# Two residual graph-convolution layers with layer norms over eight graphs

A Trainium2 kernel in raw Bass, and a series of changes to it. Each change is traced through the code, then its result is given.

The kernel handles eight graphs, seven in the loop of `over_graphs` and the last after it, with each engine running its own instruction stream, ordered against the others by semaphores alone. Per graph the tensor engine fills PSUM tiles stage by stage (`"S1"`, `"TA"`, `"S2"`, `"P"`, `"TH"`, `"Q"`, `"S3"`, `"S4"`, `"TX"`, `"V"`, `"L"`), and the scalar and vector engines empty them. Each bank has a `bank_full` and a `bank_empty` semaphore, and `full`, `emptied` and `free` turn a tile's turn on its bank into a threshold. The 0/1 incidence matrices are multiplied by operands split into high and low parts, and the pool computes the low parts in `x_lo` and the residual in `xres`, the vector engine the low parts in `m_lo`. The sync engine loads `x_in`, `w_row` and `raw` for the next graph and stores `xres`, and several buffers, such as `yv` and `unread` inside `HT`, share bytes.

## The reference

~~~python
import numpy as np
import jax
import jax.numpy as jnp
def _softmax(x, axis=-1):
    return jax.nn.softmax(x, axis=axis)
def _gelu(x):
    return jax.nn.gelu(x, approximate=True)
def _silu(x):
    return jax.nn.silu(x)
def _sigmoid(x):
    return jax.nn.sigmoid(x)
def _layernorm(x, axis=-1, eps=1e-05):
    m = jnp.mean(x, axis=axis, keepdims=True)
    v = jnp.var(x, axis=axis, keepdims=True)
    return (x - m) / jnp.sqrt(v + eps)
def _scatter_add(tgt, idx, src, axis=0):
    return tgt.at[idx].add(src)
def _segment_sum(src, seg, n):
    return jax.ops.segment_sum(src, seg, n)
kernel_name = 'mk_adj_resnorm_d2_adj_r2_625ab3'
def setup_inputs(seed: int=0):
    np.random.seed(seed)
    _w = jnp.asarray
    def _rec_inputs():
        import jax
        import jax.numpy as jnp
        _gk = jax.random.key(seed)
        x = 7.22e-05 + 1 * jax.random.normal(jax.random.fold_in(_gk, 1), (8, 1024, 256), jnp.float32)
        _a = jax.random.bernoulli(jax.random.fold_in(_gk, 2), 0.015625, (8, 1024, 1024))
        _a = jnp.logical_or(_a, jnp.swapaxes(_a, -1, -2))
        _a = jnp.logical_or(_a, jnp.eye(1024, dtype=bool))
        _af = _a.astype(jnp.float32)
        _af = _af * jax.random.uniform(jax.random.fold_in(_gk, 3), (8, 1024, 1024), jnp.float32, 0.05, 1)
        adj = _af
        return (x, adj)
    x, adj = _rec_inputs()
    def _L0_gnn_setup():
        import jax, jax.numpy as jnp
        import numpy as np
        EPS_LN = 1e-05
        def hypergraph_conv(x, adj, W, b):
            N, C, _ = adj.shape
            H = (adj != 0).astype(x.dtype)
            w = adj.reshape(N, -1)[:, :C]
            xw = jnp.einsum('ncd,hd->nch', x, W)
            Dn = jnp.einsum('nce,ne->nc', H, w)
            Dn = jnp.where(Dn > 0, 1.0 / Dn, 0.0)
            Be = H.sum(axis=1)
            Be = jnp.where(Be > 0, 1.0 / Be, 0.0)
            m = Be[:, :, None] * jnp.einsum('nce,nch->neh', H, xw)
            out = Dn[:, :, None] * jnp.einsum('nce,neh->nch', H, m)
            return out + b
        def layer_norm(x, g, b):
            mu = jnp.mean(x, axis=-1, keepdims=True)
            var = jnp.var(x, axis=-1, keepdims=True)
            return (x - mu) * jax.lax.rsqrt(var + EPS_LN) * g + b
        key = jax.random.key(seed)
        ks = jax.random.split(key, 4)
        N, C, Din, Dh, Dout = (16, 512, 256, 512, 256)
        x = jax.random.normal(ks[0], (N, C, Din), dtype=jnp.float32)
        adj = jax.random.uniform(ks[1], (N, C, C), dtype=jnp.float32, minval=0.1, maxval=1.0)
        W1 = jax.random.normal(ks[2], (Dh, Din), dtype=jnp.float32) * (1.0 / np.sqrt(Din))
        b1 = jnp.zeros((Dh,), dtype=jnp.float32)
        gamma = jnp.ones((Dh,), dtype=jnp.float32)
        beta = jnp.zeros((Dh,), dtype=jnp.float32)
        W2 = jax.random.normal(ks[3], (Dout, Dh), dtype=jnp.float32) * (1.0 / np.sqrt(Dh))
        b2 = jnp.zeros((Dout,), dtype=jnp.float32)
        return {'x': x, 'adj': adj, 'W1': W1, 'b1': b1, 'gamma': gamma, 'beta': beta, 'W2': W2, 'b2': b2}
    _L0_gnn_all = _L0_gnn_setup()
    _L0_gnn_in = {k: v for k, v in _L0_gnn_all.items() if k in ('W1', 'b1', 'gamma', 'beta', 'W2', 'b2')}
    del _L0_gnn_all
    def _L1_gnn_setup():
        import jax, jax.numpy as jnp
        import numpy as np
        EPS = 1e-06
        key = jax.random.key(seed)
        k1, k2, k3 = jax.random.split(key, 3)
        B, N, F, O = (8, 2048, 256, 256)
        x = jax.random.normal(k1, (B, N, F), dtype=jnp.float32)
        adj = jax.random.uniform(k2, (B, N, N), dtype=jnp.float32)
        W = jax.random.normal(k3, (O, 2 * F), dtype=jnp.float32) * (1.0 / np.sqrt(2 * F))
        return {'x': x, 'adj': adj, 'W': W}
    _L1_gnn_all = _L1_gnn_setup()
    _L1_gnn_in = {k: v for k, v in _L1_gnn_all.items() if k in ('W',)}
    del _L1_gnn_all
    return {'x': x, 'adj': adj, 'L0_gnn_W1': _L0_gnn_in['W1'], 'L0_gnn_b1': _L0_gnn_in['b1'], 'L0_gnn_gamma': _L0_gnn_in['gamma'], 'L0_gnn_beta': _L0_gnn_in['beta'], 'L0_gnn_W2': _L0_gnn_in['W2'], 'L0_gnn_b2': _L0_gnn_in['b2'], 'L1_gnn_W': _L1_gnn_in['W']}
def reference(x, adj, L0_gnn_W1, L0_gnn_b1, L0_gnn_gamma, L0_gnn_beta, L0_gnn_W2, L0_gnn_b2, L1_gnn_W):
    import jax
    import jax.numpy as jnp
    def _L0_gnn_ref(x, adj, W1, b1, gamma, beta, W2, b2):
        import jax, jax.numpy as jnp
        import numpy as np
        EPS_LN = 1e-05
        def hypergraph_conv(x, adj, W, b):
            N, C, _ = adj.shape
            H = (adj != 0).astype(x.dtype)
            w = adj.reshape(N, -1)[:, :C]
            xw = jnp.einsum('ncd,hd->nch', x, W)
            Dn = jnp.einsum('nce,ne->nc', H, w)
            Dn = jnp.where(Dn > 0, 1.0 / Dn, 0.0)
            Be = H.sum(axis=1)
            Be = jnp.where(Be > 0, 1.0 / Be, 0.0)
            m = Be[:, :, None] * jnp.einsum('nce,nch->neh', H, xw)
            out = Dn[:, :, None] * jnp.einsum('nce,neh->nch', H, m)
            return out + b
        def layer_norm(x, g, b):
            mu = jnp.mean(x, axis=-1, keepdims=True)
            var = jnp.var(x, axis=-1, keepdims=True)
            return (x - mu) * jax.lax.rsqrt(var + EPS_LN) * g + b
        h = jax.nn.relu(hypergraph_conv(x, adj, W1, b1))
        h = layer_norm(h, gamma, beta)
        y = hypergraph_conv(h, adj, W2, b2)
        return y + x
    def _L1_gnn_ref(x, adj, W):
        import jax, jax.numpy as jnp
        import numpy as np
        EPS = 1e-06
        deg = jnp.sum(adj, axis=-1, keepdims=True)
        agg = jnp.einsum('bij,bjf->bif', adj, x) / jnp.maximum(deg, EPS)
        cat = jnp.concatenate([x, agg], axis=2)
        out = jnp.einsum('bnf,of->bno', cat, W)
        return jax.nn.relu(out)
    x = _layernorm(x + _L0_gnn_ref(x, adj, L0_gnn_W1, L0_gnn_b1, L0_gnn_gamma, L0_gnn_beta, L0_gnn_W2, L0_gnn_b2), axis=-1)
    x = _layernorm(x + _L1_gnn_ref(x, adj, L1_gnn_W), axis=-1)
    return x
_drawn_inputs = setup_inputs
def setup_inputs(seed=0):
    import zlib
    import numpy as np
    out = dict(_drawn_inputs(seed))
    spreads = {'L0_gnn_b1': (0.0, 0.1),
     'L0_gnn_gamma': (1.0, 0.2),
     'L0_gnn_beta': (0.0, 0.1),
     'L0_gnn_b2': (0.0, 0.1)}
    factors = {}
    for name, (base, spread) in spreads.items():
        noise = np.random.default_rng([zlib.crc32(name.encode()), seed]).standard_normal(out[name].shape)
        drawn = base * np.exp(spread * noise) if base else spread * noise
        out[name] = jnp.asarray(drawn.astype(out[name].dtype))
    for name, factor in factors.items():
        out[name] = (out[name] * factor).astype(out[name].dtype)
    return out
~~~

## The kernel

This version passes the check below.

~~~python
from contextlib import ExitStack
import concourse.bass as bass
from concourse import mybir
F32 = mybir.dt.float32
F32R = mybir.dt.float32r
BF16 = mybir.dt.bfloat16
ALU = mybir.AluOpType
ACT = mybir.ActivationFunctionType
P = 128
NORM_EPS = 1e-5
DEG_EPS = 1e-6
TINY = 1.1754944e-38
PRODUCT_BANKS = {
    "S1": (0, 1, 2, 3, 4, 5, 0, 1),
    "S2": (2, 3, 4, 5),
    "P": (0, 1, 2, 0, 1, 2, 0, 1),
    "Q": (3, 4, 5, 3, 4, 5, 3, 4),
    "S3": (0, 1, 2, 5, 3, 4, 0, 1),
    "S4": (2, 5, 3, 4, 0, 1, 2, 5),
    "V": (3, 4, 0, 1, 3, 4, 0, 1),
    "L": (2, 5, 3, 4, 0, 1, 4, 5),
}
TRANSPOSE_BANKS = (6, 7)
N_BANKS = 8
GROUP = 4
LAG_T = 2
LAG_Q = 3
H_SLOTS = 3
def graph_net(nc, x, adj, W1, b1, gamma, beta, W2, b2, WL, out):
    B, C, D = x.shape
    DH = W1.shape[0]
    NT = C // P
    ND = D // P
    NH = DH // P
    CH = 512
    NCH = C // CH
    DP = D + 2
    YP = 2 * D + 1
    setup_fills = [1, 0, 0, 0, 0, 0, 3, 3]
    setup_empties = [1, 1, 1, 1, 1, 1, 3, 3]
    bank_of, nth = {}, {}
    fills = [0] * N_BANKS
    turn = [0]
    def add_job(stage, tile):
        if stage in PRODUCT_BANKS:
            bank = PRODUCT_BANKS[stage][tile]
        else:
            bank = TRANSPOSE_BANKS[turn[0] % 2]
            turn[0] += 1
        bank_of[stage, tile] = bank
        nth[stage, tile] = fills[bank]
        fills[bank] += 1
    for e in range(NT):
        add_job("S1", e)
        add_job("TA", 2 * e)
        add_job("TA", 2 * e + 1)
    for j in range(NCH * ND):
        add_job("S2", j)
    for s in range(NT + LAG_Q):
        if s < NT:
            add_job("P", s)
        if 0 <= s - LAG_T < NT:
            add_job("TH", s - LAG_T)
        if 0 <= s - LAG_Q < NT:
            add_job("Q", s - LAG_Q)
    for stage in ("S3", "S4"):
        for e in range(NT):
            add_job(stage, e)
    for i in range(NT + 1):
        if i < NT:
            add_job("TX", i)
        if i > 0:
            add_job("V", i - 1)
    for i in range(NT):
        add_job("L", i)
    ctx = ExitStack()
    with ctx:
        at = [(nc.sbuf_base + 63) // 64 * 64]
        def place(name, shape, dt, offset=None):
            n = 4 if dt != BF16 else 2
            for d in shape[1:]:
                n *= d
            if offset is None:
                offset = at[0]
                at[0] += (n + 63) // 64 * 64
            return nc.alloc_sbuf_tensor_at(name, shape, dt, offset=offset), offset, offset + (n + 63) // 64 * 64
        raw, raw_at, _ = place("raw", [P, NT, C], F32)
        H, _, _ = place("H", [P, NT, C], F32R)
        adjT, adjT_at, _ = place("adjT", [P, NT, C], F32)
        HT, HT_at, _ = place("HT", [P, NT, C], F32R)
        x_hi, _, _ = place("x_hi", [P, NT, DP], F32R)
        x_lo, _, _ = place("x_lo", [P, NT, D], F32R)
        m_hi, _, _ = place("m_hi", [P, NT, D], F32R)
        m_lo, _, _ = place("m_lo", [P, NT, D], F32R)
        x_in, _, _ = place("x_in", [P, NT, D], F32)
        xres, _, _ = place("xres", [P, NT, D], F32)
        w_row, _, _ = place("w_row", [P, C], F32)
        W1T, _, _ = place("W1T", [P, ND, DH], F32)
        gW2T, _, _ = place("gW2T", [P, NH, D], F32)
        WLT, _, _ = place("WLT", [P, ND, 2 * D], F32)
        b1_row, _, _ = place("b1_row", [P, DH], F32)
        b2_row, _, _ = place("b2_row", [P, D], F32)
        bW2_row, _, _ = place("bW2_row", [P, D], F32)
        x1T, _, _ = place("x1T", [P, 2, ND, P], F32)
        q_f32, _, _ = place("q_f32", [P, 2, D], F32)
        o_f32, _, _ = place("o_f32", [P, 2, D], F32)
        ident, _, _ = place("ident", [P, P], F32)
        small, _, _ = place("small", [P, 20, NT], F32)
        zT, _, nxt = place("zT", [P, ND, C], F32, raw_at)
        hrow, _, nxt = place("hrow", [P, H_SLOTS, DH], F32, nxt)
        xnT, _, _ = place("xnT", [P, 2, NH, P], F32, nxt)
        yv, _, nxt = place("yv", [P, NT, YP], F32, HT_at)
        unread, _, _ = place("unread", [P, C], F32, nxt)
        W1n, _, nxt = place("W1n", [P, NH, D], F32, adjT_at)
        W2n, _, nxt = place("W2n", [P, ND, DH], F32, nxt)
        WLn, _, nxt = place("WLn", [P, ND, 2 * D], F32, nxt)
        W2T, _, nxt = place("W2T", [P, NH, D], F32, nxt)
        beta_wide, _, _ = place("beta_wide", [P, NH, P], F32, nxt)
        def col(n):
            return small[:, n, :]
        (dn, dn_pos, dn_safe, dn_inv, rDn, be_safe, rBe, deg_safe, rdeg, std_h, rstd_h, std_1, rstd_1,
         std_o, rstd_o, gb) = (col(n) for n in range(16))
        gamma_c, beta_c, eps_c = gb[:, 0:NH], gb[:, NH:2 * NH], small[:, 16, 0:1]
        stats, _, _ = place("stats", [P, 3, NT, 6], F32)
        mv, _, _ = place("mv", [P, 3, NT, 2], F32)
        assert NT >= 2 * NH and at[0] <= nc.sbuf_usable_end, (at[0], nc.sbuf_usable_end)
        banks = [ctx.enter_context(nc.psum_tensor(f"bank{n}", [P, 512], F32)) for n in range(N_BANKS)]
        def sem(name):
            return ctx.enter_context(nc.semaphore(name))
        bank_full = [sem(f"bank_full{n}") for n in range(N_BANKS)]
        bank_empty = [sem(f"bank_empty{n}") for n in range(N_BANKS)]
        raw_loaded = [sem(f"raw_loaded{n}") for n in range(NT // 2)]
        x_loaded, w_loaded, weights_loaded, rows_loaded = (
            sem(n) for n in ("x_loaded", "w_loaded", "weights_loaded", "rows_loaded"))
        ident_zero, ident_ready, eps_ready, ones_ready, x_split, x_hi_done, xb_part, xb_ready = (
            sem(n) for n in ("ident_zero", "ident_ready", "eps_ready", "ones_ready", "x_split", "x_hi_done",
                             "xb_part", "xb_ready"))
        q_hi_done, q_split, y_ones = (sem(n) for n in ("q_hi_done", "q_split", "y_ones"))
        H_ready, HT_ready, dn_ready, rDn_part, rDn_ready = (
            sem(n) for n in ("H_ready", "HT_ready", "dn_ready", "rDn_part", "rDn_ready"))
        be_done, rBe_ready, m_hi_done = (sem(n) for n in ("be_done", "rBe_ready", "m_hi_done"))
        relu_done = sem("relu_done")
        deg_done, rdeg_done, o_done, sum_done = (sem(n) for n in ("deg_done", "rdeg_done", "o_done", "sum_done"))
        norms = ("h", "1", "o")
        var_done = {n: sem(f"var_done_{n}") for n in norms}
        std_done = {n: sem(f"std_done_{n}") for n in norms}
        rstd_done = {n: sem(f"rstd_done_{n}") for n in norms}
        normed = {n: sem(f"normed_{n}") for n in norms}
        W2T_scaled, beta_wide_done = sem("W2T_scaled"), sem("beta_wide_done")
        out_stored = sem("out_stored")
        def bank(stage, tile):
            return banks[bank_of[stage, tile]]
        def full(stage, tile, b):
            n = bank_of[stage, tile]
            return bank_full[n], b * fills[n] + (setup_fills[n] + nth[stage, tile] + 1)
        def emptied(stage, tile, b):
            n = bank_of[stage, tile]
            return bank_empty[n], b * fills[n] + (setup_empties[n] + nth[stage, tile] + 1)
        def free(stage, tile, b):
            n = bank_of[stage, tile]
            return bank_empty[n], b * fills[n] + (setup_empties[n] + nth[stage, tile])
        def fills_bank(ins, stage, tile):
            ins.then_inc(bank_full[bank_of[stage, tile]], 1)
        def empties_bank(ins, stage, tile):
            ins.then_inc(bank_empty[bank_of[stage, tile]], 1)
        def over_graphs(eng, graph):
            with eng.Fori(0, B - 1) as b:
                graph(b, True)
            graph(B - 1, False)
        block = ctx.enter_context(nc.Block())
        @block.sync
        def _(sp):
            def load_graph(b):
                for j in range(NT // 2):
                    sp.dma_start(raw[:, 2 * j:2 * j + 2, :],
                                 adj[b, 2 * j * P:(2 * j + 2) * P, :].rearrange("(t p) e -> p t e", p=P))\
                      .then_inc(raw_loaded[j], 16)
            def load_x(b):
                sp.dma_start(x_in[:, :, :], x[b, :, :].rearrange("(t p) d -> p t d", p=P)).then_inc(x_loaded, 16)
            def load_w(b):
                sp.dma_start(w_row[:, :], adj[b, 0, :].partition_broadcast(P)).then_inc(w_loaded, 16)
            load_x(0)
            load_w(0)
            load_graph(0)
            def graph(b, more):
                if more:
                    sp.wait_ge(dn_ready, b * NT + NT)
                    load_w(b + 1)
                    sp.wait_ge(xb_ready, b + 1)
                    sp.wait_ge(x_split, b + 1)
                    load_x(b + 1)
                    sp.wait_ge(*full("Q", NT - 1, b))
                    load_graph(b + 1)
                for j in range(NT // 2):
                    sp.wait_ge(normed["o"], b * NT + 2 * j + 2)
                    sp.dma_start(out[b, 2 * j * P:(2 * j + 2) * P, :].rearrange("(t p) d -> p t d", p=P),
                                 xres[:, 2 * j:2 * j + 2, :]).then_inc(out_stored, 16)
            over_graphs(sp, graph)
            sp.wait_ge(out_stored, 16 * (NT // 2) * B)
        @block.gpsimd
        def _(pool):
            nc.gpsimd.memset(ident[:, :], 0.0).then_inc(ident_zero, 1)
            nc.gpsimd.memset(x_hi[:, :, D:DP].bitcast(F32), 1.0).then_inc(ones_ready, 1)
            nc.gpsimd.memset(eps_c, NORM_EPS).then_inc(eps_ready, 1)
            pool.wait_ge(ident_zero, 1)
            nc.gpsimd.affine_select(out=ident[:, :], in_=ident[:, :], compare_op=ALU.not_equal, fill=1.0,
                                    base=0, pattern=[[-1, P]], channel_multiplier=1).then_inc(ident_ready, 1)
            def split_x(b):
                pool.wait_ge(x_hi_done, b + 1)
                nc.gpsimd.tensor_tensor(x_lo[:, :, :], x_in[:, :, :], x_hi[:, :, 0:D].bitcast(F32), ALU.subtract)\
                  .then_inc(x_split, 1)
            split_x(0)
            pool.wait_ge(rows_loaded, 16 * 4)
            def residual(b):
                nc.gpsimd.tensor_tensor(xres[:, :, :], x_in[:, :, :], x_in[:, :, :], ALU.add).then_inc(xb_part, 1)
                pool.wait_ge(xb_part, b + 1)
                nc.gpsimd.tensor_tensor(xres[:, :, :], xres[:, :, :],
                                        b2_row[:, :].unsqueeze(1).to_broadcast([P, NT, D]), ALU.add)\
                  .then_inc(xb_ready, 1)
            residual(0)
            def graph(b, more):
                for i in range(NT):
                    pool.wait_ge(q_hi_done, b * NT + i + 1)
                    nc.gpsimd.tensor_tensor(x_lo[:, i, :], q_f32[:, i % 2, :], x_hi[:, i, 0:D].bitcast(F32),
                                            ALU.subtract).then_inc(q_split, 1)
                if more:
                    split_x(b + 1)
                    pool.wait_ge(out_stored, b * (16 * (NT // 2)) + 16 * (NT // 2))
                    residual(b + 1)
            over_graphs(pool, graph)
        @block.scalar
        def _(act):
            for k in range(1):
                act.dma_start(W1n[:, :, :], W1.rearrange("(t p) d -> p t d", p=P)).then_inc(weights_loaded, 16)
                act.dma_start(W2n[:, :, :], W2.rearrange("(t p) d -> p t d", p=P)).then_inc(weights_loaded, 16)
                act.dma_start(WLn[:, :, :], WL.rearrange("(t p) d -> p t d", p=P)).then_inc(weights_loaded, 16)
                act.dma_start(b1_row[:, :], b1.partition_broadcast(P)).then_inc(rows_loaded, 16)
                act.dma_start(b2_row[:, :], b2.partition_broadcast(P)).then_inc(rows_loaded, 16)
                act.dma_start(gamma_c, gamma.rearrange("(k p) -> p k", p=P), allow_slow_non_contiguous=True).then_inc(rows_loaded, 16)
                act.dma_start(beta_c, beta.rearrange("(k p) -> p k", p=P), allow_slow_non_contiguous=True).then_inc(rows_loaded, 16)
            targets = [W1T[:, d, :] for d in range(ND)] + \
                      [W2T[:, 2 * k:2 * k + 2, :].rearrange("p k o -> p (k o)") for k in range(NH // 2)] + \
                      [WLT[:, d, :] for d in range(ND)]
            for n, target in enumerate(targets):
                tb = TRANSPOSE_BANKS[n % 2]
                act.wait_ge(bank_full[tb], n // 2 + 1)
                nc.scalar.activation(target, banks[tb][:, :], ACT.Copy).then_inc(bank_empty[tb], 1)
            def take_m_hi(stage, e, b, n):
                act.wait_ge(*full(stage, e, b))
                act.wait_ge(rBe_ready, b * NT + (e + 1 if stage == "S1" else NT))
                nc.scalar.activation(m_hi[:, e, :], bank(stage, e)[:, 0:D], ACT.Identity, scale=rBe[:, e:e + 1])\
                  .then_inc(m_hi_done, 1)
            def root(norm, which, std, i, b):
                act.wait_ge(var_done[norm], b * NT + i + 1)
                nc.scalar.activation(std[:, i:i + 1], mv[:, which, i, 1:2], ACT.Sqrt, bias=eps_c)\
                  .then_inc(std_done[norm], 1)
            def split_x_hi(b):
                act.wait_ge(x_loaded, b * 16 + 16)
                nc.scalar.activation(x_hi[:, :, 0:D], x_in[:, :, :], ACT.Copy).then_inc(x_hi_done, 1)
            act.wait_ge(eps_ready, 1)
            split_x_hi(0)
            def graph(b, more):
                for e in range(NT):
                    take_m_hi("S1", e, b, e)
                    for half in range(2):
                        job = 2 * e + half
                        act.wait_ge(*full("TA", job, b))
                        empties_bank(nc.scalar.activation(
                            adjT[:, half * 4:half * 4 + 4, e * P:(e + 1) * P],
                            bank("TA", job)[:, :].rearrange("p (k c) -> p k c", c=P), ACT.Copy), "TA", job)
                for j in range(NCH * ND):
                    ch, d = divmod(j, ND)
                    act.wait_ge(*full("S2", j, b))
                    empties_bank(nc.scalar.activation(zT[:, d, ch * CH:(ch + 1) * CH], bank("S2", j)[:, :],
                                                      ACT.Copy), "S2", j)
                for s in range(NT + LAG_Q):
                    if s < NT:
                        act.wait_ge(*emptied("P", s, b))
                        nc.scalar.activation(hrow[:, s % H_SLOTS, :], hrow[:, s % H_SLOTS, :], ACT.Relu)\
                          .then_inc(relu_done, 1)
                    if 0 <= s - LAG_T < NT:
                        i = s - LAG_T
                        act.wait_ge(*full("TH", i, b))
                        empties_bank(nc.scalar.activation(xnT[:, i % 2, :, :].rearrange("p k c -> p (k c)"),
                                                          bank("TH", i)[:, :], ACT.Copy), "TH", i)
                    if s < NT:
                        root("h", 0, std_h, s, b)
                    if s >= LAG_Q:
                        i = s - LAG_Q
                        act.wait_ge(*emptied("Q", i, b))
                        nc.scalar.activation(x_hi[:, i, 0:D], q_f32[:, i % 2, :], ACT.Copy).then_inc(q_hi_done, 1)
                for e in range(NT):
                    take_m_hi("S3", e, b, NT + e)
                if more:
                    split_x_hi(b + 1)
                for i in range(NT):
                    root("1", 1, std_1, i, b)
                for i in range(NT + 1):
                    if i < NT:
                        act.wait_ge(*full("TX", i, b))
                        empties_bank(nc.scalar.activation(x1T[:, i % 2, :, :].rearrange("p k c -> p (k c)"),
                                                          bank("TX", i)[:, 0:D], ACT.Copy), "TX", i)
                    if i > 0:
                        act.wait_ge(*full("V", i - 1, b))
                        empties_bank(nc.scalar.activation(yv[:, i - 1, 0:2 * D], bank("V", i - 1)[:, :], ACT.Copy),
                                     "V", i - 1)
                for i in range(NT):
                    root("o", 2, std_o, i, b)
            over_graphs(act, graph)
        @block.vector
        def _(dve):
            def build_H(b):
                dve.wait_ge(w_loaded, b * 16 + 16)
                for c in range(NT):
                    dve.wait_ge(raw_loaded[c // 2], b * 16 + 16)
                    nc.vector.tensor_scalar(H[:, c, :], raw[:, c, :], 0.0, None, ALU.not_equal).then_inc(H_ready, 1)
                    if c > 0:
                        dve.wait_ge(dn_ready, b * NT + c)
                    nc.vector.scalar_tensor_tensor(out=unread[:, :], in0=raw[:, c, :], scalar=0.0, in1=w_row[:, :],
                                                   op0=ALU.not_equal, op1=ALU.mult,
                                                   accum_out=dn[:, c:c + 1]).then_inc(dn_ready, 1)
            def moments(norm, which, src, i, b):
                nc.vector.bn_stats(stats[:, which, i, :], src)
                dve.drain()
                nc.vector.bn_aggr(mv[:, which, i, :], stats[:, which, i, :]).then_inc(var_done[norm], 1)
            def normalise(norm, which, rows, std, rstd, i, b):
                dve.wait_ge(std_done[norm], b * NT + i + 1)
                nc.vector.reciprocal(rstd[:, i:i + 1], std[:, i:i + 1]).then_inc(rstd_done[norm], 1)
                dve.wait_ge(rstd_done[norm], b * NT + i + 1)
                nc.vector.tensor_scalar(rows, rows, mv[:, which, i, 0:1], rstd[:, i:i + 1],
                                        ALU.subtract, ALU.mult).then_inc(normed[norm], 1)
            def take_m_lo(stage, e, b, n):
                dve.wait_ge(m_hi_done, b * (2 * NT) + (n + 1))
                empties_bank(nc.vector.scalar_tensor_tensor(
                    out=m_lo[:, e, :], in0=bank(stage, e)[:, 0:D], scalar=rBe[:, e:e + 1],
                    in1=m_hi[:, e, :].bitcast(F32), op0=ALU.mult, op1=ALU.subtract), stage, e)
            def build_HT(c, b):
                dve.wait_ge(*emptied("TA", 2 * c, b))
                dve.wait_ge(*emptied("TA", 2 * c + 1, b))
                nc.vector.tensor_scalar(HT[:, :, c * P:(c + 1) * P], adjT[:, :, c * P:(c + 1) * P], 0.0, None,
                                        ALU.not_equal).then_inc(HT_ready, 1)
            for n in range(1, TRANSPOSE_BANKS[0]):
                nc.vector.memset(banks[n][:, 0:1], 0.0).then_inc(bank_empty[n], 1)
            dve.wait_ge(rows_loaded, 16 * 4)
            for k in range(NH):
                nc.vector.tensor_copy(beta_wide[:, k, :], beta_c[:, k:k + 1].to_broadcast([P, P]))\
                  .then_inc(beta_wide_done, 1)
            for n in range(NH // 2):
                tb = TRANSPOSE_BANKS[(ND + n) % 2]
                dve.wait_ge(bank_empty[tb], (ND + n) // 2 + 1)
                for k in (2 * n, 2 * n + 1):
                    nc.vector.tensor_scalar(gW2T[:, k, :], W2T[:, k, :], gamma_c[:, k:k + 1], None, ALU.mult)\
                      .then_inc(W2T_scaled, 1)
            dve.wait_ge(bank_full[0], 1)
            nc.vector.tensor_copy(bW2_row[:, :], banks[0][:, 0:D]).then_inc(bank_empty[0], 1)
            build_H(0)
            def graph(b, more):
                dve.wait_ge(dn_ready, b * NT + NT)
                nc.vector.tensor_scalar(dn_pos, dn, 0.0, None, ALU.is_gt).then_inc(rDn_part, 1)
                nc.vector.tensor_scalar(dn_safe, dn, TINY, None, ALU.max).then_inc(rDn_part, 1)
                dve.wait_ge(rDn_part, b * 3 + 2)
                nc.vector.reciprocal(dn_inv, dn_safe).then_inc(rDn_part, 1)
                dve.wait_ge(rDn_part, b * 3 + 3)
                nc.vector.tensor_tensor(rDn, dn_inv, dn_pos, ALU.mult).then_inc(rDn_ready, 1)
                for e in range(NT):
                    dve.wait_ge(*full("S1", e, b))
                    nc.vector.tensor_scalar(be_safe[:, e:e + 1], bank("S1", e)[:, D:D + 1], 1.0, None, ALU.max)\
                      .then_inc(be_done, 1)
                    dve.wait_ge(be_done, b * NT + e + 1)
                    nc.vector.reciprocal(rBe[:, e:e + 1], be_safe[:, e:e + 1]).then_inc(rBe_ready, 1)
                    if e > 0:
                        build_HT(e - 1, b)
                    take_m_lo("S1", e, b, e)
                build_HT(NT - 1, b)
                dve.wait_ge(rDn_ready, b + 1)
                for s in range(NT + LAG_Q):
                    if s < NT:
                        dve.wait_ge(*full("P", s, b))
                        empties_bank(nc.vector.scalar_tensor_tensor(
                            out=hrow[:, s % H_SLOTS, :], in0=bank("P", s)[:, :], scalar=rDn[:, s:s + 1],
                            in1=b1_row[:, :], op0=ALU.mult, op1=ALU.add), "P", s)
                    if 0 <= s - 1 < NT:
                        normalise("h", 0, hrow[:, (s - 1) % H_SLOTS, :], std_h, rstd_h, s - 1, b)
                    if s < NT:
                        dve.wait_ge(relu_done, b * NT + s + 1)
                        moments("h", 0, hrow[:, s % H_SLOTS, :], s, b)
                    if s >= LAG_Q:
                        i = s - LAG_Q
                        dve.wait_ge(*full("Q", i, b))
                        if i >= 2:
                            dve.wait_ge(q_split, b * NT + i - 1)
                        empties_bank(nc.vector.tensor_tensor(q_f32[:, i % 2, :], bank("Q", i)[:, 0:D],
                                                             bW2_row[:, :], ALU.add), "Q", i)
                for e in range(NT):
                    take_m_lo("S3", e, b, NT + e)
                dve.wait_ge(xb_ready, b + 1)
                for i in range(NT + 1):
                    if i < NT:
                        dve.wait_ge(*full("S4", i, b))
                        empties_bank(nc.vector.scalar_tensor_tensor(
                            out=xres[:, i, :], in0=bank("S4", i)[:, 0:D], scalar=rDn[:, i:i + 1],
                            in1=xres[:, i, :], op0=ALU.mult, op1=ALU.add), "S4", i)
                        dve.wait_ge(*emptied("S4", i, b))
                        moments("1", 1, xres[:, i, :], i, b)
                    if i > 0:
                        normalise("1", 1, xres[:, i - 1, :], std_1, rstd_1, i - 1, b)
                nc.vector.memset(yv[:, :, 2 * D:YP], 1.0).then_inc(y_ones, 1)
                if more:
                    build_H(b + 1)
                for i in range(NT + 1):
                    if i < NT:
                        dve.wait_ge(*full("L", i, b))
                        nc.vector.tensor_scalar(deg_safe[:, i:i + 1], bank("L", i)[:, D:D + 1], DEG_EPS, None,
                                                ALU.max).then_inc(deg_done, 1)
                        dve.wait_ge(deg_done, b * NT + i + 1)
                        nc.vector.reciprocal(rdeg[:, i:i + 1], deg_safe[:, i:i + 1]).then_inc(rdeg_done, 1)
                        dve.wait_ge(rdeg_done, b * NT + i + 1)
                        empties_bank(nc.vector.scalar_tensor_tensor(
                            out=o_f32[:, i % 2, :], in0=bank("L", i)[:, 0:D], scalar=rdeg[:, i:i + 1],
                            in1=yv[:, i, 0:D], op0=ALU.mult, op1=ALU.add), "L", i)
                        dve.wait_ge(*emptied("L", i, b))
                        nc.vector.scalar_tensor_tensor(out=xres[:, i, :], in0=o_f32[:, i % 2, :], scalar=0.0,
                                                       in1=xres[:, i, :], op0=ALU.max, op1=ALU.add)\
                          .then_inc(sum_done, 1)
                        dve.wait_ge(sum_done, b * NT + i + 1)
                        moments("o", 2, xres[:, i, :], i, b)
                    if i > 0:
                        normalise("o", 2, xres[:, i - 1, :], std_o, rstd_o, i - 1, b)
            over_graphs(dve, graph)
        @block.tensor
        def _(pe):
            mm = nc.tensor.matmul
            pe.wait_ge(ident_ready, 1)
            pe.wait_ge(weights_loaded, 16 * 3)
            fours = [[W1n[:, h, d * P:(d + 1) * P] for h in range(NH)] for d in range(ND)] + \
                    [[W2n[:, o, k * P:(k + 1) * P] for k in (2 * n, 2 * n + 1) for o in range(ND)]
                     for n in range(NH // 2)] + \
                    [[WLn[:, o, (side * ND + d) * P:(side * ND + d + 1) * P] for side in range(2) for o in range(ND)]
                     for d in range(ND)]
            for n, four in enumerate(fours):
                tb = TRANSPOSE_BANKS[n % 2]
                if n >= 2:
                    pe.wait_ge(bank_empty[tb], n // 2)
                for j, src in enumerate(four):
                    last = nc.tensor.transpose(banks[tb][:, j * P:(j + 1) * P], src, ident[:, :])
                last.then_inc(bank_full[tb], 1)
            pe.wait_ge(beta_wide_done, NH)
            for n in range(NH // 2):
                pe.wait_ge(bank_empty[TRANSPOSE_BANKS[(ND + n) % 2]], (ND + n) // 2 + 1)
            for k in range(NH):
                last = mm(banks[0][:, 0:D], beta_wide[:, k, :], W2T[:, k, :], start=(k == 0), stop=(k == NH - 1))
            last.then_inc(bank_full[0], 1)
            pe.wait_ge(W2T_scaled, NH)
            pe.wait_ge(ones_ready, 1)
            def tiled(stage, b, n_cols, ready, parts, operands):
                def one(i, k):
                    for part in range(parts):
                        lhsT, rhs = operands(k, i, part)
                        last = mm(bank(stage, i)[:, 0:n_cols], lhsT, rhs, start=(k == 0 and part == 0),
                                  stop=(k == NT - 1 and part == parts - 1))
                    if k == NT - 1:
                        fills_bank(last, stage, i)
                for k in range(NT):
                    ready(k)
                    for i in range(GROUP):
                        if k == 0:
                            pe.wait_ge(*free(stage, i, b))
                        one(i, k)
                for i in range(GROUP, NT):
                    pe.wait_ge(*free(stage, i, b))
                    for k in range(NT):
                        one(i, k)
            def graph(b, more):
                pe.wait_ge(x_split, b + 1)
                for e in range(NT):
                    pe.wait_ge(*free("S1", e, b))
                    acc = bank("S1", e)
                    for c in range(NT):
                        if e == 0:
                            pe.wait_ge(H_ready, b * NT + c + 1)
                        lhsT = H[:, c, e * P:(e + 1) * P]
                        hi = (acc[:, 0:DP], lhsT, x_hi[:, c, :])
                        lo = (acc[:, 0:D], lhsT, x_lo[:, c, :])
                        for n, args in enumerate((hi, lo) if c < NT - 1 else (lo, hi)):
                            last = mm(*args, start=(c == 0 and n == 0), stop=(c == NT - 1 and n == 1))
                    fills_bank(last, "S1", e)
                    for half in range(2):
                        job = 2 * e + half
                        pe.wait_ge(*free("TA", job, b))
                        for k in range(4):
                            kt = half * 4 + k
                            last = nc.tensor.transpose(bank("TA", job)[:, k * P:(k + 1) * P],
                                                       raw[:, e, kt * P:(kt + 1) * P], ident[:, :])
                        fills_bank(last, "TA", job)
                for ch in range(NCH):
                    pe.wait_ge(HT_ready, b * NT + (ch + 1) * (NT // NCH))
                    for k in range(NT):
                        if ch == 0:
                            pe.wait_ge(*emptied("S1", k, b))
                        for d in range(ND):
                            job = ch * ND + d
                            if k == 0:
                                pe.wait_ge(*free("S2", job, b))
                            for n, m in enumerate((m_hi, m_lo)):
                                last = mm(bank("S2", job)[:, :], m[:, k, d * P:(d + 1) * P],
                                          HT[:, k, ch * CH:(ch + 1) * CH], start=(k == 0 and n == 0),
                                          stop=(k == NT - 1 and n == 1))
                            if k == NT - 1:
                                fills_bank(last, "S2", job)
                for s in range(NT + LAG_Q):
                    if s < NT:
                        pe.wait_ge(*free("P", s, b))
                        if s % (CH // P) == 0:
                            for d in range(ND):
                                pe.wait_ge(*emptied("S2", s // (CH // P) * ND + d, b))
                        for d in range(ND):
                            last = mm(bank("P", s)[:, :], zT[:, d, s * P:(s + 1) * P], W1T[:, d, :],
                                      start=(d == 0), stop=(d == ND - 1))
                        fills_bank(last, "P", s)
                    i = s - LAG_T
                    if 0 <= i < NT:
                        pe.wait_ge(*free("TH", i, b))
                        pe.wait_ge(normed["h"], b * NT + i + 1)
                        for k in range(NH):
                            last = nc.tensor.transpose(bank("TH", i)[:, k * P:(k + 1) * P],
                                                       hrow[:, i % H_SLOTS, k * P:(k + 1) * P], ident[:, :])
                        fills_bank(last, "TH", i)
                    i = s - LAG_Q
                    if 0 <= i < NT:
                        pe.wait_ge(*free("Q", i, b))
                        pe.wait_ge(*emptied("TH", i, b))
                        for k in range(NH):
                            last = mm(bank("Q", i)[:, 0:D], xnT[:, i % 2, k, :], gW2T[:, k, :],
                                      start=(k == 0), stop=(k == NH - 1))
                        fills_bank(last, "Q", i)
                tiled("S3", b, D, lambda c: pe.wait_ge(q_split, b * NT + c + 1), 2,
                      lambda c, e, part: (H[:, c, e * P:(e + 1) * P], (x_hi, x_lo)[part][:, c, 0:D]))
                tiled("S4", b, D, lambda e: pe.wait_ge(*emptied("S3", e, b)), 2,
                      lambda e, i, part: (HT[:, e, i * P:(i + 1) * P], (m_hi, m_lo)[part][:, e, :]))
                for i in range(NT + 1):
                    if i < NT:
                        pe.wait_ge(*free("TX", i, b))
                        pe.wait_ge(normed["1"], b * NT + i + 1)
                        for d in range(ND):
                            last = nc.tensor.transpose(bank("TX", i)[:, d * P:(d + 1) * P],
                                                       xres[:, i, d * P:(d + 1) * P], ident[:, :])
                        fills_bank(last, "TX", i)
                    if i > 0:
                        j = i - 1
                        pe.wait_ge(*free("V", j, b))
                        pe.wait_ge(*emptied("TX", j, b))
                        for d in range(ND):
                            last = mm(bank("V", j)[:, :], x1T[:, j % 2, d, :], WLT[:, d, :],
                                      start=(d == 0), stop=(d == ND - 1))
                        fills_bank(last, "V", j)
                pe.wait_ge(y_ones, b + 1)
                tiled("L", b, D + 1, lambda j: pe.wait_ge(*emptied("V", j, b)), 1,
                      lambda j, i, part: (adjT[:, j, i * P:(i + 1) * P], yv[:, j, D:YP]))
            over_graphs(pe, graph)
_INS = ['x', 'adj', 'L0_gnn_W1', 'L0_gnn_b1', 'L0_gnn_gamma', 'L0_gnn_beta', 'L0_gnn_W2', 'L0_gnn_b2', 'L1_gnn_W']
def kernel(**inputs):
    import numpy as _np
    import concourse.bacc as _bacc
    from concourse import mybir as _mybir
    from concourse.bass_utils import run_bass_kernel_spmd as _run
    nc = _bacc.Bacc("TRN2", target_bir_lowering=False, num_devices=1)
    arrays, args = {}, []
    for name in _INS:
        a = _np.ascontiguousarray(inputs[name])
        arrays[f"in_{name}_dram"] = a
        args.append(nc.dram_tensor(f"in_{name}_dram", a.shape, _mybir.dt.from_np(a.dtype), kind="ExternalInput").ap())
    shape = inputs['x'].shape
    args.append(nc.dram_tensor("out_0_dram", shape, _mybir.dt.from_np(_np.dtype('float32')),
                               kind="ExternalOutput").ap())
    graph_net(nc, *args)
    r = _run(nc, [arrays], core_ids=[0])
    return r.results[0]["out_0_dram"]
~~~

## The check

Each version is built for the chip and then run in the instruction-level simulator with its race detector on. The run must end, and the outputs must be finite and agree with the reference within bounds. A version can fail by a data race (a PSUM bank conflict among them), a semaphore race, a deadlock, NaN or inf, wrong values, a read of memory that it has not written, or a refusal by the build. The simulator fills memory that was never written with NaN and refuses most reads of bytes that still belong to an earlier tile.

## Change 1, to the kernel above

~~~diff
--- before.py
+++ after.py
@@ -37,7 +37,6 @@
     DP = D + 2
     YP = 2 * D + 1
     setup_fills = [1, 0, 0, 0, 0, 0, 3, 3]
-    setup_empties = [1, 1, 1, 1, 1, 1, 3, 3]
     bank_of, nth = {}, {}
     fills = [0] * N_BANKS
     turn = [0]
@@ -155,10 +154,10 @@
             return bank_full[n], b * fills[n] + (setup_fills[n] + nth[stage, tile] + 1)
         def emptied(stage, tile, b):
             n = bank_of[stage, tile]
-            return bank_empty[n], b * fills[n] + (setup_empties[n] + nth[stage, tile] + 1)
+            return bank_empty[n], b * fills[n] + (setup_fills[n] + nth[stage, tile] + 1)
         def free(stage, tile, b):
             n = bank_of[stage, tile]
-            return bank_empty[n], b * fills[n] + (setup_empties[n] + nth[stage, tile])
+            return bank_empty[n], b * fills[n] + (setup_fills[n] + nth[stage, tile])
         def fills_bank(ins, stage, tile):
             ins.then_inc(bank_full[bank_of[stage, tile]], 1)
         def empties_bank(ins, stage, tile):
@@ -211,22 +210,19 @@
                   .then_inc(x_split, 1)
             split_x(0)
             pool.wait_ge(rows_loaded, 16 * 4)
-            def residual(b):
+            def graph(b, more):
+                pool.wait_ge(out_stored, b * (16 * (NT // 2)))
                 nc.gpsimd.tensor_tensor(xres[:, :, :], x_in[:, :, :], x_in[:, :, :], ALU.add).then_inc(xb_part, 1)
                 pool.wait_ge(xb_part, b + 1)
                 nc.gpsimd.tensor_tensor(xres[:, :, :], xres[:, :, :],
                                         b2_row[:, :].unsqueeze(1).to_broadcast([P, NT, D]), ALU.add)\
                   .then_inc(xb_ready, 1)
-            residual(0)
-            def graph(b, more):
                 for i in range(NT):
                     pool.wait_ge(q_hi_done, b * NT + i + 1)
                     nc.gpsimd.tensor_tensor(x_lo[:, i, :], q_f32[:, i % 2, :], x_hi[:, i, 0:D].bitcast(F32),
                                             ALU.subtract).then_inc(q_split, 1)
                 if more:
                     split_x(b + 1)
-                    pool.wait_ge(out_stored, b * (16 * (NT // 2)) + 16 * (NT // 2))
-                    residual(b + 1)
             over_graphs(pool, graph)
         @block.scalar
         def _(act):
@@ -339,8 +335,6 @@
                 dve.wait_ge(*emptied("TA", 2 * c + 1, b))
                 nc.vector.tensor_scalar(HT[:, :, c * P:(c + 1) * P], adjT[:, :, c * P:(c + 1) * P], 0.0, None,
                                         ALU.not_equal).then_inc(HT_ready, 1)
-            for n in range(1, TRANSPOSE_BANKS[0]):
-                nc.vector.memset(banks[n][:, 0:1], 0.0).then_inc(bank_empty[n], 1)
             dve.wait_ge(rows_loaded, 16 * 4)
             for k in range(NH):
                 nc.vector.tensor_copy(beta_wide[:, k, :], beta_c[:, k:k + 1].to_broadcast([P, P]))\
~~~

The change removes `setup_empties` and the setup memsets on banks 1 to 5, bases `emptied` and `free` on `setup_fills`, and moves the residual to the start of the pool's `graph`. Two things are to be checked: whether the `bank_empty` thresholds equal the increments each bank receives, and whether `xres` is rewritten only after the previous graph's stores and before `load_x` replaces `x_in`.

During setup `bank_empty[0]` gets 1, from the copy into `bW2_row`, and banks 6 and 7 get 3 each from the six `targets` copies. Banks 1 to 5 get none once the memsets are gone. That is `setup_fills = [1, 0, 0, 0, 0, 0, 3, 3]`. Each tile of a graph is emptied once, so `b * fills[n]` counts earlier graphs; bank 1 has 11 tiles. `free("S1", 1, 0)` is 0 and no read is outstanding there, and `emptied("S1", 7, 0)` is 2, tiles 1 and 7. A tile's first matmul has `start` set, so bank contents are not needed.

Before its first add the pool waits for `out_stored` at b * 64. SP issues 4 stores of 16 per graph, and graph b's stores need `normed["o"]`, behind `xb_ready` b + 1, so b * 64 means all earlier stores. From the pool those stores need `xb_ready` b and nothing later than `q_split` b * 8, both raised in the pool's graph b - 1, so no circle forms.

`x_in` has landed, since `split_x(b)` waited for `x_hi_done`. `load_x(b + 1)` waits for `xb_ready` and `x_split` at b + 1, which follow every pool read of it.

Verdict: it passes the check.

Result: the version passed the check.

## Change 2, to the kernel above

~~~diff
--- before.py
+++ after.py
@@ -22,7 +22,7 @@
 }
 TRANSPOSE_BANKS = (6, 7)
 N_BANKS = 8
-GROUP = 4
+GROUP = 2
 LAG_T = 2
 LAG_Q = 3
 H_SLOTS = 3
@@ -130,8 +130,9 @@
         bank_full = [sem(f"bank_full{n}") for n in range(N_BANKS)]
         bank_empty = [sem(f"bank_empty{n}") for n in range(N_BANKS)]
         raw_loaded = [sem(f"raw_loaded{n}") for n in range(NT // 2)]
-        x_loaded, w_loaded, weights_loaded, rows_loaded = (
-            sem(n) for n in ("x_loaded", "w_loaded", "weights_loaded", "rows_loaded"))
+        x_loaded, w_loaded, weights_loaded, rows_loaded, bias_loaded, table_loaded = (
+            sem(n) for n in ("x_loaded", "w_loaded", "weights_loaded", "rows_loaded", "bias_loaded",
+                              "table_loaded"))
         ident_zero, ident_ready, eps_ready, ones_ready, x_split, x_hi_done, xb_part, xb_ready = (
             sem(n) for n in ("ident_zero", "ident_ready", "eps_ready", "ones_ready", "x_split", "x_hi_done",
                              "xb_part", "xb_ready"))
~~~

The change lowers `GROUP` from 4 to 2 in `tiled` and allocates two further semaphores, `bias_loaded` and `table_loaded`. Two things are to be checked: whether every `one(i, k)` of `"S3"`, `"S4"` and `"L"` still runs after its `ready(k)` and `free` waits with banks filled in the counted order, and whether the added semaphores fit the available number and leave no wait without an increment.

In `tiled` the first loop runs `ready(k)` for k = 0 to 7 and then tiles 0 and 1; the second loop takes tiles 2 to 7. All eight `ready(k)` waits precede the second loop and semaphores only rise, so every `one(i, k)` follows its `ready(k)`. `free` stands at `k == 0` for tiles 0 and 1, and ahead of the k loop for the others.

The two groups open together lie on different banks: 0 and 1 for `"S3"`, 2 and 5 for `"S4"` and `"L"`. On each bank the tiles are still filled in index order, as `nth` counts them. A repeated bank, such as `"S3"` tile 6 on bank 0 after tile 0 or `"L"` tile 6 on bank 4 after tile 3, waits for a lower tile. Its fill is already issued, and DVE drains tiles in index order, so no circle forms.

The kernel allocates 63 semaphores and now 65. The Trainium skill, "Trainium Kernel Development and Optimization", gives 256 per NeuronCore. No wait names `bias_loaded` or `table_loaded`, so their lack of increments blocks nothing.

Verdict: it passes the check.

Result: the version passed the check.

## Change 3, on top of change 1

~~~diff
--- before.py
+++ after.py
@@ -310,8 +310,7 @@
                 for c in range(NT):
                     dve.wait_ge(raw_loaded[c // 2], b * 16 + 16)
                     nc.vector.tensor_scalar(H[:, c, :], raw[:, c, :], 0.0, None, ALU.not_equal).then_inc(H_ready, 1)
-                    if c > 0:
-                        dve.wait_ge(dn_ready, b * NT + c)
+                for c in range(NT):
                     nc.vector.scalar_tensor_tensor(out=unread[:, :], in0=raw[:, c, :], scalar=0.0, in1=w_row[:, :],
                                                    op0=ALU.not_equal, op1=ALU.mult,
                                                    accum_out=dn[:, c:c + 1]).then_inc(dn_ready, 1)
@@ -383,6 +382,8 @@
                         dve.wait_ge(*full("Q", i, b))
                         if i >= 2:
                             dve.wait_ge(q_split, b * NT + i - 1)
+                        else:
+                            dve.wait_ge(q_split, b * NT)
                         empties_bank(nc.vector.tensor_tensor(q_f32[:, i % 2, :], bank("Q", i)[:, 0:D],
                                                              bW2_row[:, :], ALU.add), "Q", i)
                 for e in range(NT):
~~~

The change splits `build_H` into two loops, drops its wait on `dn_ready` between `scalar_tensor_tensor` instructions, and adds a `q_split` wait for the first two `"Q"` tiles. Two things are to be checked: whether successive writes of `unread` on the vector engine are ordered as the check demands, and whether `q_split` reaches `b * NT` before those tiles without a circular wait.

In the second loop of `build_H` eight `scalar_tensor_tensor` instructions each write all 1024 columns of `unread[:, :]`, and each increments `dn_ready` once. The waits left in `build_H` are on `w_loaded` and `raw_loaded`, both raised by DMAs and both ahead of the second loop. Between the write at `c = 0` and the write at `c = 1` there is no wait for `dn_ready` to reach 1.

Only their place on the vector queue orders the two. The Trainium skill, "VectorE: DVE Perf Modes", states that the drain between vector instructions is a start-to-start gap and not a data-visibility fence. The second write of `unread` is therefore not synchronised with the first, already in `build_H(0)`, and the race detector rejects it. The values in `unread` are scratch and the `dn` columns are distinct, so a chip would not be harmed; the check's rule is broken.

The `q_split` wait stands in `graph`, after that point. Its `b * NT` was already demanded by `"S3"` of graph b - 1, whose tiles DVE drained, and it is 0 for b = 0, so it closes no circle.

Verdict: it fails with a data race.

Result: the version failed with a data race.

~~~text
RaceCondition: Single-core race (core 0)
WRITE(unread_75) without proper synchronization with prior op WRITE(unread_75) which is DVE instruction #18, but this WRITE is only synchronized with DVE instructions through #4.
Prior Instruction I-872 : DVE TensorScalarPtr out=[dt.float32@unread_75_set:[[1024, 128], [1, 1024]], dt.float32@small_70_set:[[160, 128], [1, 1]]] in=[dt.float32@raw_49_set:[[8192, 128], [1, 1024]], 0, dt.float32@w_row_59_set:[[1024, 128], [1, 1024]]] op0=AluOpType.not_equal reverse0=False op1=AluOpType.mult reverse1=False apply_transpose=False is_tensor_scalar_addr=False is_scalar_tensor_tensor=True is_tensor_tensor_scan=False negate_second_output=False  update:S[dn_ready]++1
[cut]
~~~

## Change 4, to the kernel above

~~~diff
--- before.py
+++ after.py
@@ -293,9 +293,11 @@
                     take_m_hi("S3", e, b, NT + e)
                 if more:
                     split_x_hi(b + 1)
-                for i in range(NT):
+                for i in range(NT - 1):
                     root("1", 1, std_1, i, b)
                 for i in range(NT + 1):
+                    if i == 1:
+                        root("1", 1, std_1, NT - 1, b)
                     if i < NT:
                         act.wait_ge(*full("TX", i, b))
                         empties_bank(nc.scalar.activation(x1T[:, i % 2, :, :].rearrange("p k c -> p (k c)"),
@@ -310,7 +312,6 @@
         @block.vector
         def _(dve):
             def build_H(b):
-                dve.wait_ge(w_loaded, b * 16 + 16)
                 for c in range(NT):
                     dve.wait_ge(raw_loaded[c // 2], b * 16 + 16)
                     nc.vector.tensor_scalar(H[:, c, :], raw[:, c, :], 0.0, None, ALU.not_equal).then_inc(H_ready, 1)
~~~

The change moves the scalar engine's last `root("1", ...)` of each graph behind the first `"TX"` copy and deletes the `w_loaded` wait from `build_H`. Two things are to be checked: whether `"TX"` tile 0 can be filled before `std_done["1"]` receives its last increment, and whether the load of `w_row` has landed before `scalar_tensor_tensor` reads it in `build_H`.

ACT runs `root("1", ...)` for tiles 0 to 6, then copies `"TX"` tile 0, then runs the root of tile 7. `"TX"` tile 0 needs `normed["1"]` at b * 8 + 1, which needs `std_done["1"]` at b * 8 + 1, the root of tile 0. DVE drains `"S4"` tile 7 and computes its moments at i = 7, before `normalise` of tile 6, whose root is among the first seven. So `"S4"` completes, tile 0 is transposed and copied, and the root of tile 7 finds `var_done["1"]` at b * 8 + 8. Of the `"TX"` tiles only tile 7 needs that root, and ACT waits for it later.

SP issues `load_w` ahead of `load_graph` for every graph. The destination and source of both have a slowest dimension of 128, so each DMA uses SP's rings on all 16 engines. The Trainium skill, "DMA: Bandwidth & Descriptors", states that an engine's semaphore increment lands only after every earlier write from that engine. `raw_loaded[0]` at b * 16 + 16 counts all 16 engines, so `w_row` has landed before the first `scalar_tensor_tensor` reads it.

Verdict: it passes the check.

Result: the version passed the check.

## Change 5, on top of change 1

~~~diff
--- before.py
+++ after.py
@@ -335,6 +335,8 @@
                 dve.wait_ge(*emptied("TA", 2 * c + 1, b))
                 nc.vector.tensor_scalar(HT[:, :, c * P:(c + 1) * P], adjT[:, :, c * P:(c + 1) * P], 0.0, None,
                                         ALU.not_equal).then_inc(HT_ready, 1)
+            for n in range(1, TRANSPOSE_BANKS[0]):
+                nc.vector.memset(banks[n][:, 0:1], 0.0).then_inc(bank_empty[n], 1)
             dve.wait_ge(rows_loaded, 16 * 4)
             for k in range(NH):
                 nc.vector.tensor_copy(beta_wide[:, k, :], beta_c[:, k:k + 1].to_broadcast([P, P]))\
@@ -383,6 +385,8 @@
                         dve.wait_ge(*full("Q", i, b))
                         if i >= 2:
                             dve.wait_ge(q_split, b * NT + i - 1)
+                        else:
+                            dve.wait_ge(q_split, b * NT)
                         empties_bank(nc.vector.tensor_tensor(q_f32[:, i % 2, :], bank("Q", i)[:, 0:D],
                                                              bW2_row[:, :], ALU.add), "Q", i)
                 for e in range(NT):
~~~

The change adds memsets on banks 1 to 5 that each increment `bank_empty`, and a `q_split` wait for the first two `"Q"` tiles. Two things are to be checked: whether the thresholds that `emptied` and `free` compute from `setup_fills` match the increments `bank_empty` receives on those banks, and whether `q_split` reaches `b * NT` before those tiles without a circular wait.

Each restored memset adds 1 to `bank_empty` of banks 1 to 5, while `setup_fills` holds 0 for them, so every threshold there is one short of the tile it names. `"S1"` tiles 1 and 7 use bank 1 with `nth` 0 and 1. `emptied("S1", 7, 0)` asks for 0 + 1 + 1 = 2, and the memset plus `take_m_lo` of tile 1 make 2.

The `"S2"` loop thus passes `k = 7` early, and its matmul reads `m_hi[:, 7, :]`. The tensor engine's other waits do not reach that write. `free("TA", 15, 0)` covers ACT up to the copy of job 13, which stands before `take_m_hi("S1", 7, ...)`. `HT_ready` at 4 covers DVE up to `build_HT(3)`. Bank 0 has an exact threshold, so the wait at `k = 6` covers tile 6 and no more. ACT's write of `m_hi[:, 7, :]` and the matmul's read have no order: a data race.

The `q_split` wait is sound. `"S3"` of graph b - 1 was filled behind `q_split` at b * 8, and DVE drained those tiles before graph b.

Verdict: it fails with a data race.

Result: the version failed with a data race.

~~~text
RaceCondition: Single-core race (core 0)
READ(m_hi_55) without proper synchronization with prior op WRITE(m_hi_55) which is Activation instruction #36, but this READ is only synchronized with Activation instructions through #35.
Prior Instruction I-393 : ACT Activation wait:S[rBe_ready]>=R[Activation_tmp_390] out=[dt.float32r@m_hi_55_set+1792:[[2048, 128], [1, 256]]] in=[dt.float32@bank1_set:[[512, 128], [1, 256]], 0, dt.float32@small_70_set+55:[[160, 128], [1, 1]], 0] func=ActivationFunctionType.Identity  update:S[m_hi_done]++1
[cut]
~~~

## Change 6, on top of change 1

~~~diff
--- before.py
+++ after.py
@@ -141,6 +141,7 @@
         relu_done = sem("relu_done")
         deg_done, rdeg_done, o_done, sum_done = (sem(n) for n in ("deg_done", "rdeg_done", "o_done", "sum_done"))
         norms = ("h", "1", "o")
+        stats_done = {n: sem(f"stats_done_{n}") for n in norms}
         var_done = {n: sem(f"var_done_{n}") for n in norms}
         std_done = {n: sem(f"std_done_{n}") for n in norms}
         rstd_done = {n: sem(f"rstd_done_{n}") for n in norms}
@@ -205,6 +206,8 @@
             nc.gpsimd.affine_select(out=ident[:, :], in_=ident[:, :], compare_op=ALU.not_equal, fill=1.0,
                                     base=0, pattern=[[-1, P]], channel_multiplier=1).then_inc(ident_ready, 1)
             def split_x(b):
+                pool.wait_ge(x_loaded, b * 16 + 16)
+                nc.gpsimd.tensor_copy(x_hi[:, :, 0:D], x_in[:, :, :]).then_inc(x_hi_done, 1)
                 pool.wait_ge(x_hi_done, b + 1)
                 nc.gpsimd.tensor_tensor(x_lo[:, :, :], x_in[:, :, :], x_hi[:, :, 0:D].bitcast(F32), ALU.subtract)\
                   .then_inc(x_split, 1)
@@ -218,11 +221,16 @@
                                         b2_row[:, :].unsqueeze(1).to_broadcast([P, NT, D]), ALU.add)\
                   .then_inc(xb_ready, 1)
                 for i in range(NT):
+                    pool.wait_ge(*emptied("Q", i, b))
+                    nc.gpsimd.tensor_copy(x_hi[:, i, 0:D], q_f32[:, i % 2, :]).then_inc(q_hi_done, 1)
                     pool.wait_ge(q_hi_done, b * NT + i + 1)
                     nc.gpsimd.tensor_tensor(x_lo[:, i, :], q_f32[:, i % 2, :], x_hi[:, i, 0:D].bitcast(F32),
                                             ALU.subtract).then_inc(q_split, 1)
                 if more:
+                    pool.wait_ge(*full("S3", NT - 1, b))
                     split_x(b + 1)
+                pool.wait_ge(*full("S4", NT - 1, b))
+                nc.gpsimd.memset(yv[:, :, 2 * D:YP], 1.0).then_inc(y_ones, 1)
             over_graphs(pool, graph)
         @block.scalar
         def _(act):
@@ -250,11 +258,7 @@
                 act.wait_ge(var_done[norm], b * NT + i + 1)
                 nc.scalar.activation(std[:, i:i + 1], mv[:, which, i, 1:2], ACT.Sqrt, bias=eps_c)\
                   .then_inc(std_done[norm], 1)
-            def split_x_hi(b):
-                act.wait_ge(x_loaded, b * 16 + 16)
-                nc.scalar.activation(x_hi[:, :, 0:D], x_in[:, :, :], ACT.Copy).then_inc(x_hi_done, 1)
             act.wait_ge(eps_ready, 1)
-            split_x_hi(0)
             def graph(b, more):
                 for e in range(NT):
                     take_m_hi("S1", e, b, e)
@@ -269,26 +273,20 @@
                     act.wait_ge(*full("S2", j, b))
                     empties_bank(nc.scalar.activation(zT[:, d, ch * CH:(ch + 1) * CH], bank("S2", j)[:, :],
                                                       ACT.Copy), "S2", j)
-                for s in range(NT + LAG_Q):
+                for s in range(NT + LAG_T):
                     if s < NT:
                         act.wait_ge(*emptied("P", s, b))
                         nc.scalar.activation(hrow[:, s % H_SLOTS, :], hrow[:, s % H_SLOTS, :], ACT.Relu)\
                           .then_inc(relu_done, 1)
-                    if 0 <= s - LAG_T < NT:
+                    if 0 <= s - LAG_T:
                         i = s - LAG_T
                         act.wait_ge(*full("TH", i, b))
                         empties_bank(nc.scalar.activation(xnT[:, i % 2, :, :].rearrange("p k c -> p (k c)"),
                                                           bank("TH", i)[:, :], ACT.Copy), "TH", i)
                     if s < NT:
                         root("h", 0, std_h, s, b)
-                    if s >= LAG_Q:
-                        i = s - LAG_Q
-                        act.wait_ge(*emptied("Q", i, b))
-                        nc.scalar.activation(x_hi[:, i, 0:D], q_f32[:, i % 2, :], ACT.Copy).then_inc(q_hi_done, 1)
                 for e in range(NT):
                     take_m_hi("S3", e, b, NT + e)
-                if more:
-                    split_x_hi(b + 1)
                 for i in range(NT):
                     root("1", 1, std_1, i, b)
                 for i in range(NT + 1):
@@ -310,14 +308,13 @@
                 for c in range(NT):
                     dve.wait_ge(raw_loaded[c // 2], b * 16 + 16)
                     nc.vector.tensor_scalar(H[:, c, :], raw[:, c, :], 0.0, None, ALU.not_equal).then_inc(H_ready, 1)
-                    if c > 0:
-                        dve.wait_ge(dn_ready, b * NT + c)
+                for c in range(NT):
                     nc.vector.scalar_tensor_tensor(out=unread[:, :], in0=raw[:, c, :], scalar=0.0, in1=w_row[:, :],
                                                    op0=ALU.not_equal, op1=ALU.mult,
                                                    accum_out=dn[:, c:c + 1]).then_inc(dn_ready, 1)
             def moments(norm, which, src, i, b):
-                nc.vector.bn_stats(stats[:, which, i, :], src)
-                dve.drain()
+                nc.vector.bn_stats(stats[:, which, i, :], src).then_inc(stats_done[norm], 1)
+                dve.wait_ge(stats_done[norm], b * NT + i + 1)
                 nc.vector.bn_aggr(mv[:, which, i, :], stats[:, which, i, :]).then_inc(var_done[norm], 1)
             def normalise(norm, which, rows, std, rstd, i, b):
                 dve.wait_ge(std_done[norm], b * NT + i + 1)
@@ -383,6 +380,8 @@
                         dve.wait_ge(*full("Q", i, b))
                         if i >= 2:
                             dve.wait_ge(q_split, b * NT + i - 1)
+                        else:
+                            dve.wait_ge(q_split, b * NT)
                         empties_bank(nc.vector.tensor_tensor(q_f32[:, i % 2, :], bank("Q", i)[:, 0:D],
                                                              bW2_row[:, :], ALU.add), "Q", i)
                 for e in range(NT):
@@ -398,7 +397,6 @@
                         moments("1", 1, xres[:, i, :], i, b)
                     if i > 0:
                         normalise("1", 1, xres[:, i - 1, :], std_1, rstd_1, i - 1, b)
-                nc.vector.memset(yv[:, :, 2 * D:YP], 1.0).then_inc(y_ones, 1)
                 if more:
                     build_H(b + 1)
                 for i in range(NT + 1):
~~~

The change moves the `x_hi` copies and the `yv` ones memset to the pool, replaces the drain in `moments` with `stats_done`, splits `build_H`'s loop without its `dn_ready` wait, and adds a `q_split` wait. Two things are to be checked: whether the pool writes `x_hi` and `yv` only after `"S3"` and `"S4"` finish reading the bytes, and whether successive `unread` writes are ordered as the check demands.

The pool's `split_x(b + 1)` stands behind `full("S3", NT - 1, b)`, the last matmul of `"S3"`. Matmuls complete in program order, so all reads of `x_hi` and `x_lo` are over. Its `x_loaded` wait needs `load_x(b + 1)`, whose own waits ask for `dn_ready`, `xb_ready` and `x_split` of graph b, all raised earlier. `yv` is placed at `HT_at`, and its memset stands behind `full("S4", NT - 1, b)`, the last matmul that reads `HT`; `"L"` waits for `y_ones`. This place holds.

In the second loop of `build_H` eight `scalar_tensor_tensor` instructions write the whole of `unread[:, :]`, one after another. Each increments `dn_ready`, but no wait for `dn_ready` stands between them, and the earlier `raw_loaded` waits concern DMAs. The write at `c = 1` is tied to that at `c = 0` by queue position alone, which the race detector does not accept as synchronisation for these two vector writes. The conflict arises in `build_H(0)`, ahead of the first `stats_done` and `q_split` waits.

`unread` is scratch, so a chip would not be harmed; the check's rule is broken.

Verdict: it fails with a data race.

Result: the version failed with a data race.

~~~text
RaceCondition: Single-core race (core 0)
WRITE(unread_75) without proper synchronization with prior op WRITE(unread_75) which is DVE instruction #18, but this WRITE is only synchronized with DVE instructions through #4.
Prior Instruction I-891 : DVE TensorScalarPtr out=[dt.float32@unread_75_set:[[1024, 128], [1, 1024]], dt.float32@small_70_set:[[160, 128], [1, 1]]] in=[dt.float32@raw_49_set:[[8192, 128], [1, 1024]], 0, dt.float32@w_row_59_set:[[1024, 128], [1, 1024]]] op0=AluOpType.not_equal reverse0=False op1=AluOpType.mult reverse1=False apply_transpose=False is_tensor_scalar_addr=False is_scalar_tensor_tensor=True is_tensor_tensor_scan=False negate_second_output=False  update:S[dn_ready]++1
[cut]
~~~
